# Window attention, causal rotary attention and two gated feed-forward passes, batched

A Trainium2 kernel in raw Bass, and a series of changes to it. Each change is traced through the code, then its result is given.

After `prepare(0)`, a loop over `b` and one unrolled last round each run `feed_forward` stage 0, `attention_b` and `feed_forward` stage 1, while steps of the next batch's window attention ride inside the loop's feed-forward blocks. In `attention_b` the tensor engine writes row scores, the vector engine takes their maxima, and `max_turn`, `max_hi` and `max_lo` turn these into two fp16 halves in `mxh`, which two DMAs per pair of heads carry into rows 64 and 65 of `qs`. Column scores in banks 3 to 5 then go through Exp into one of three `pt` slots. The scalar and vector engines share the columns of the high half `ph`, GPSIMD and the vector engine share the columns of the low half `pl`, and `values` multiplies both by `va`. Counted semaphores order the engines inside a block, and `all_engine_barrier` clears the signals passed to it between blocks.

## The inputs

The reference program's inputs, by name, type and shape:

~~~text
L0_attn_a_x: float32 [4, 512, 256]
L0_attn_a_qkv_w: float32 [16, 48]
L0_attn_a_conv_w0: float32 [8, 1, 3, 3]
L0_attn_a_conv_b0: float32 [8]
L0_attn_a_conv_w1: float32 [8, 1, 3, 3]
L0_attn_a_conv_b1: float32 [8]
L0_attn_a_proj_w: float32 [16, 16]
L0_attn_a_proj_b: float32 [16]
L0_attn_a_ln_w: float32 [16]
L0_attn_a_ln_b: float32 [16]
L0_attn_b_w_qkv: float32 [768, 256]
L0_attn_b_b_qkv: float32 [768]
L0_ffn_gate_W_packed: int32 [2048, 128]
L0_ffn_gate_scales: float32 [2048, 8]
L0_ffn_up_W_packed: int32 [2048, 128]
L0_ffn_up_scales: float32 [2048, 8]
L0_ffn_down_W_packed: int32 [256, 1024]
L0_ffn_down_scales: float32 [256, 64]
~~~

## The kernel

This version passes the check below. Parts that the changes do not touch are left out, as marked.

~~~python
from contextlib import ExitStack
import numpy as np
import concourse.bass as bass
from concourse import mybir
P = 128
B, ROWS, D = 4, 512, 256
RT = ROWS // P
KT = D // P
CH = 16
HCH = CH // 2
WIN = 8
HALVES = D // (WIN * CH)
WG = RT * HALVES
BLK = WIN * HCH
F = 2048
NCH = F // P
QB = 32
NH, HD = 16, 16
HG = P // HD
OW = 64
OUT = 2 * (HD + 1)
PR = 3
EPS = 1e-5
NEG = -1e30
X_EXP = 11
W_EXP = 12
I_EXP = -8
WB_EXP = 6
MAX_EXP = 8
C_ID, C_MQK, C_MKQ, C_COS, C_SIN = 0, 128, 256, 384, 896
C_BOTH = 1408
C_ALL = C_BOTH + OUT
QK_STRIP = {3: (0, 512), 2: (512, 384), 0: (896, 128), 1: (1024, 256)}
KQ_STRIP = {0: (0, 512), 1: (512, 384), 3: (896, 128), 2: (1024, 256)}
STRIPS = 1280
TAKEN = (1, 3, 3, 4)
MATRICES = ("gate", "up", "down")
SIGNALS = """
# ... lines 39 to 57 left out
def program(nc, x, a_qkv_blocks, a_shifted_blocks, a_proj_blocks, a_taps, a_conv_bias, a_proj_w, a_rows,
# ... lines 59 to 61 left out
    ALU = mybir.AluOpType
    ACT = mybir.ActivationFunctionType
    AX = mybir.AxisListType
    ctx = ExitStack()
    with ctx:
        def sb(name, shape, dt=f32):
            return ctx.enter_context(nc.sbuf_tensor(name, shape, dt))
        s = {}
        for name in SIGNALS:
            s[name] = ctx.enter_context(nc.semaphore(name))
# ... lines 72 to 130 left out
        banks = ctx.enter_context(nc.psum_tensor("banks", [P, 8, 512], f32))
        def bank(i, n=1):
            return banks[:, i:i + n, :].rearrange("p a b -> p (a b)")
        def chain(eng, sem):
            count = [0]
            def link(ins):
                count[0] += 1
                ins.then_inc(sem, 1)
                eng.wait_ge(sem, count[0])
            return link
        def ln_gather(dve, link):
            for j in range(RT):
                ins = nc.vector.bn_aggr(mv[:, j, :], stats[:, j, :])
            link(ins)
            nc.vector.tensor_scalar(veps[:], mv[:, :, 1], EPS, 2.0 ** (-2 * X_EXP), ALU.add, ALU.mult
                                    ).then_inc(s["var_ready"], 1)
        def ln_root(pool):
            pool.wait_ge(s["var_ready"], 1)
            nc.gpsimd.tensor_tensor(rstd[:], veps[:], half_neg[:, 0:RT], ALU.pow).then_inc(s["rstd_ready"], 1)
        def ln_apply(dve, src):
            dve.wait_ge(s["rstd_ready"], 1)
            for j in range(RT):
                nc.vector.tensor_scalar(xn[:, j, :], src[:, j, :], mv[:, j, 0:1], rstd[:, j:j + 1],
                                        ALU.subtract, ALU.mult).then_inc(s["xn_ready"], 1)
        def keep_clock(o, count):
            for _ in range(count):
                nc.tensor.matmul(o, w_hi[0][:, 0:P], w_hi[0][:, 0:ROWS], start=True, stop=True)
        def transpose_rows(pe, columns, wait_products):
            keep_clock(bank(0), wait_products)
            for j in range(RT):
                pe.wait_ge(s["xn_ready"], j + 1)
                for kt in range(KT):
                    ins = nc.tensor.transpose(bank(6 + kt)[:, j * P:(j + 1) * P], columns(xn[:, j, :], kt), ident)
            ins.then_inc(s["xt_ready"], 1)
            keep_clock(bank(0), 3)
# ... lines 166 to 179 left out
        R = 3
# ... lines 181 to 188 left out
        LAG = 2
# ... lines 190 to 199 left out
        def window_view(t, br, which=None):
            v = t[:, :, which, :] if which is not None else t.rearrange("p a b c -> p a (b c)")
            v = v.rearrange("p a (b c) -> p a b c", c=HCH)
            return v if br == 0 else v.rearrange("p a b c -> p b a c")
        A_STEPS = 16
# ... lines 205 to 220 left out
        def a_qk_products(pool, br, gs):
            q, k = (window_view(qkv[br], br, w) for w in range(2))
            for g in gs:
                if br:
                    pool.wait_ge(s["a_qk_summed"], g // 2 + 1)
                nc.gpsimd.tensor_tensor(
                    prod[:, g, :].rearrange("p (i j c) -> p i j c", i=WIN, j=WIN),
                    q[:, g].unsqueeze(2).broadcast_to([P, WIN, WIN, HCH]),
                    k[:, g].unsqueeze(1).broadcast_to([P, WIN, WIN, HCH]), ALU.mult
                ).then_inc(s["a_qk_ready"], 1)
        def a_av_products(eng, br, gs, ready):
            v = window_view(qkv[br], br, 2)
            for g in gs:
                if br:
                    eng.wait_ge(s["a_av_summed"], g // 2 + 1)
                (nc.gpsimd if ready == "a_av_ready" else nc.vector).tensor_tensor(
                    prod[:, g, :].rearrange("p (i c j) -> p i c j", i=WIN, j=WIN),
                    score[br][:, g].unsqueeze(2).broadcast_to([P, WIN, HCH, WIN]),
                    v[:, g].rearrange("p j c -> p c j").unsqueeze(1).broadcast_to([P, WIN, HCH, WIN]),
                    ALU.mult).then_inc(s[ready], 1)
# ... lines 241 to 365 left out
        def a_qk_sums(dve, link, br, n):
            dve.wait_ge(s["a_qk_ready"], WG * br + 2 * n + 2)
            nc.vector.tensor_reduce(score[br][:, 2 * n:2 * n + 2].rearrange("p g i j -> p (g i j)"),
                                    prod[:, 2 * n:2 * n + 2].rearrange("p g (s c) -> p (g s) c", c=HCH),
                                    AX.X, ALU.add).then_inc(s["a_qk_summed"], 1)
        def a_score_shift(dve, link, br):
            dve.wait_ge(s["a_qk_summed"], 4 * (br + 1))
            s64 = score[br][:].rearrange("p g i j -> p (g i) j")
            link(nc.vector.tensor_reduce(smx[:], s64, AX.X, ALU.max))
            nc.vector.tensor_tensor(s64, s64, smx[:].unsqueeze(2).broadcast_to([P, WG * WIN, WIN]),
                                    ALU.subtract).then_inc(s["a_score_shifted"], 1)
        def a_prob_sums(dve, link, br):
            dve.wait_ge(s["a_exp2_ready" if br else "a_exp_ready"], 1)
            r = rsum[br][:].rearrange("p g i -> p (g i)")
            link(nc.vector.tensor_reduce(r, score[br][:].rearrange("p g i j -> p (g i) j"), AX.X, ALU.add))
            link(nc.vector.reciprocal(r, r))
        def a_av_sums(dve, link, br, n):
            o = window_view(xbr[br], br)
            dve.wait_ge(s["a_av_ready"], 6 * br + (2, 3, 5, 6)[n])
            if n % 2:
                dve.wait_ge(s["a_av_own_ready"], 2 * br + n // 2 + 1)
            for g in (2 * n, 2 * n + 1):
                ins = nc.vector.tensor_reduce(
                    o[:, g], prod[:, g, :].rearrange("p (i c j) -> p i c j", c=HCH, j=WIN), AX.X, ALU.add)
            ins.then_inc(s["a_av_summed"], 1)
        def a_branch_end(dve, link, br):
            o = window_view(xbr[br], br)
            dve.wait_ge(s["a_av_summed"], 4 * (br + 1))
            link(nc.vector.tensor_tensor(o, o, rsum[br][:].unsqueeze(3).broadcast_to([P, WG, WIN, HCH]), ALU.mult))
            nc.vector.tensor_tensor(o, o, window_view(qkv[br], br, 3), ALU.add).then_inc(s["a_branch_ready"], 1)
        def a_vector(dve, link, stage, i):
            full = [P, RT * CH, CH]
# ... lines 398 to 479 left out
        CODES_AT = {(0, 0): 0, (0, 3): 1, (0, 10): 2}
        BITS_AT = {(0, 1): 0, (0, 4): 1, (0, 12): 2}
        VALUES_AT = {(0, 2): 0, (0, 8): 1, (1, 3): 2}
        SCALE_AT = {(0, 0): 0, (0, 3): 1, (0, 8): 2}
        HIGH_AT = {(0, 2): 0, (0, 8): 1, (1, 3): 2}
        LOW_AT = {(0, 3): 0, (0, 13): 1, (1, 5): 2}
# ... lines 486 to 516 left out
        def prepare(b):
            with nc.Block() as block:
# ... lines 519 to 534 left out
                    def attn_a(dst, src):
                        sp.dma_start(dst, src).then_inc(s["attn_a_weights_in"], 16)
                    def attn_b(dst, src):
                        sp.dma_start(dst, src).then_inc(s["attn_b_weights_in"], 16)
# ... lines 539 to 574 left out
                    def between(at):
                        if at in LOW_AT:
                            m = LOW_AT[at]
                            pool.wait_ge(s["weight_hi_ready"], m + 1)
                            nc.gpsimd.tensor_tensor(w_lo[m][:], wf, w_hi[m][:], ALU.subtract
                                                    ).then_inc(s["weight_lo_ready"], 1)
# ... lines 581 to 596 left out
                def _(act):
                    def between(at):
                        if at in SCALE_AT:
                            m = SCALE_AT[at]
                            act.wait_ge(s["scale_factor_ready"], 1)
                            act.wait_ge(s[MATRICES[m] + "_scale_in"], 16 if m < 2 else 16 * (F // D))
                            nc.scalar.activation(scale[m % 2], scale[m % 2], ACT.Copy, scale=rpow2[:, m:m + 1]
                                                 ).then_inc(s["scale_scaled"], 1)
                        if at in HIGH_AT:
                            m = HIGH_AT[at]
                            act.wait_ge(s["weight_f32_ready"], m + 1)
                            nc.scalar.activation(w_hi[m][:], wf, ACT.Copy).then_inc(s["weight_hi_ready"], 1)
# ... lines 609 to 622 left out
                def _(pe):
                    pe.wait_ge(s["conv_bias_ready"], 1)
                    pe.wait_ge(s["attn_a_weights_in"], 16 * 8)
                    nc.tensor.matmul(bank(0)[:, 0:CH], conv_bias_wide[:], proj[:], start=True, stop=True
                                     ).then_inc(s["conv_bias_projected"], 1)
                    pe.wait_ge(s["consts_in"], 16)
                    pe.wait_ge(s["blocks_ready"], 1)
                    for i in range(A_STEPS):
                        a_tensor(pe, 0, i)
                    pe.wait_ge(s["a_qkv_out"], WG)
                    for i in range(A_STEPS):
                        a_tensor(pe, 1, i)
                @block.vector
                def _(dve):
# ... lines 637 to 657 left out
                    link(nc.vector.tensor_tensor(bd1[:, 3], shifted[:, 0], shifted[:, 1], ALU.add))
                    nc.vector.tensor_tensor(bd1[:, 3], bd1[:, 3], shifted[:, 2], ALU.add
                                            ).then_inc(s["blocks_ready"], 1)
                    for i in range(1, A_STEPS):
                        a_vector(dve, link, 0, i)
                        weights_vector(dve, link, (0, i))
                    dve.wait_ge(s["conv_bias_projected"], 1)
                    link(nc.vector.tensor_tensor(pb_, pb_, bank(0)[:, 0:CH], ALU.add))
                    for rows, w, mean in ((bdp[:], WIN, centre[:]),
                                          (pb_.unsqueeze(1), 1, centre[:, 0:1])):
                        n = rows.shape[0]
                        link(nc.vector.tensor_reduce(mean, rows, AX.X, ALU.add))
                        link(nc.vector.tensor_scalar(mean, mean, -1.0 / CH, None, ALU.mult))
                        link(nc.vector.tensor_tensor(rows, rows, mean.unsqueeze(2).broadcast_to([n, w, CH]), ALU.add))
                    dve.wait_ge(s["consts_in"], 16)
                    nc.vector.tensor_copy(masks[:, 0, :], ident)
# ... lines 674 to 688 left out
        def feed_forward(b, stage, next_b):
            last = stage == 1
            side = next_b is not None
            with nc.Block() as block:
                @block.sync
                def _(sp):
                    if side:
                        a_sync(sp, stage, next_b, True)
                    if last:
                        sp.wait_ge(s["f_done"], RT)
                        sp.dma_start(out[bass.ds(b, 1)].rearrange("o (j p) w -> p (o j) w", p=P), xn
                                     ).then_inc(s["x_out_stored"], 16)
                        if not side:
                            sp.wait_ge(s["x_out_stored"], 16)
                @block.gpsimd
                def _(pool):
                    ln_root(pool)
                    for i in range(NCH):
                        pool.wait_ge(s["inter_hi_ready"], i + 1)
                        if i >= R:
                            pool.wait_ge(s["down_used"], i - R + 1)
                        nc.gpsimd.tensor_tensor(il[i % R], inter[i % R], ih[i % R], ALU.subtract
                                                ).then_inc(s["inter_lo_ready"], 1)
                        if side:
                            a_gpsimd(pool, stage, i)
# ... lines 714 to 718 left out
                    def square(i):
                        act.wait_ge(s["gate_ready"], i + 1)
                        if i >= 2:
                            act.wait_ge(s["cubic_ready"], i - 1)
                        nc.scalar.activation(sq[i % 2], bank(i % 2), ACT.Square, scale=c_sq[:, 0:1]
                                             ).then_inc(s["square_ready"], 1)
# ... lines 725 to 743 left out
                def _(pe):
                    transpose_rows(pe, lambda r, kt: r.rearrange("p (m k) -> p k m", k=KT)[:, kt],
                                   12 if stage == 0 else 6)
                    def hidden(m, i, o):
                        n = 0
                        for w, xx, ready in ((w_hi[m], xh, "xt_evacuated"), (w_lo[m], xh, None),
                                             (w_hi[m], xl, "xt_lo_ready")):
                            for kt in range(KT):
                                if i == m == 0 and ready:
                                    pe.wait_ge(s[ready], kt + 1)
                                c = kt * F + i * P
                                ins = nc.tensor.matmul(o, w[:, c:c + P], xx[:, kt, :],
                                                       start=n == 0, stop=n == 3 * KT - 1)
                                n += 1
                        return ins
                    def down(i):
                        c = i * D
                        pe.wait_ge(s["inter_hi_ready"], i + 1)
                        for n, (w, v) in enumerate(((w_hi[2], ih), (w_lo[2], ih), (w_hi[2], il))):
                            if n == 2:
                                pe.wait_ge(s["inter_lo_ready"], i + 1)
                            for ht in range(KT):
                                ins = nc.tensor.matmul(bank(4 + ht), w[:, c + ht * P:c + (ht + 1) * P], v[i % R],
                                                       start=i == 0 and n == 0, stop=i == NCH - 1 and n == 2)
                        ins.then_inc(s["down_used"], 1)
                    for i in range(NCH + LAG):
# ... lines 770 to 774 left out
                        if i >= LAG:
                            down(i - LAG)
                        if side and i < A_STEPS:
                            a_tensor(pe, stage, i)
                    pe.wait_ge(s["down_out"], 1)
# ... lines 780 to 786 left out
                def _(dve):
                    link = chain(dve, s["dve_chain"])
                    if stage == 0:
                        dve.wait_ge(s["a_back"], 16)
                        for j in range(RT):
                            nc.vector.tensor_tensor(X[:, j], xa[:, j], a_back[:, j], ALU.add
                                                    ).then_inc(s["x_taken"], 1)
                        for j in range(RT):
# ... lines 795 to 801 left out
                    for kt in range(KT):
                        dve.wait_ge(s["xt_evacuated"], kt + 1)
                        nc.vector.tensor_tensor(xl[:, kt, :], bank(6 + kt), xh[:, kt, :], ALU.subtract
                                                ).then_inc(s["xt_lo_ready"], 1)
                    def cubic(i):
                        dve.wait_ge(s["square_ready"], i + 1)
                        if i >= 2:
                            dve.wait_ge(s["tanh_ready"], i - 1)
                        nc.vector.scalar_tensor_tensor(cub[i % 2], sq[i % 2], 1.0, bank(i % 2), ALU.add, ALU.mult
                                                       ).then_inc(s["cubic_ready"], 1)
                    cubic(0)
                    for i in range(NCH):
                        dve.wait_ge(s["tanh_ready"], i + 1)
                        link(nc.vector.scalar_tensor_tensor(gl[i % 2], th[i % 2], 1.0, bank(i % 2),
                                                            ALU.add, ALU.mult))
                        dve.wait_ge(s["up_ready"], i + 1)
                        if i >= R:
# ... lines 819 to 830 left out
                    for j in range(RT):
                        dve.wait_ge(s["down_t_ready"], j + 1)
                        nc.vector.tensor_tensor((xn if last else X)[:, j], X[:, j], bank(j)[:, 0:D], ALU.add
                                                ).then_inc(s["f_done"], 1)
                        if stage == 0 and j:
                            dve.wait_ge(s["f_done"], j)
                            nc.vector.bn_stats(stats[:, j - 1, :], X[:, j - 1, :])
                    if stage == 0:
                        dve.wait_ge(s["f_done"], RT)
                        link(nc.vector.bn_stats(stats[:, RT - 1, :], X[:, RT - 1, :]))
            nc.all_engine_barrier(sems_to_clear=all_signals if stage == 0 or not side else stage_signals)
        arena_at[0] = 0
        qs = part([66, NH, ROWS], f16)
        ks = part([66, NH, ROWS], f16)
        heads_at = arena_at[0]
        qf = part([P, 4, ROWS])
        rsin = part([P, 4, ROWS])
        rh = part([P, 4, ROWS], f16)
        rl = part([P, 4, ROWS], f16)
        vf = part([P, RT, NH, HD])
        arena_at[0] = heads_at
        pt = [part([P, STRIPS]) for _ in range(PR)]
        ph = [part([P, STRIPS], f16) for _ in range(PR)]
        pl = [part([P, STRIPS], f16) for _ in range(PR)]
        ot = [row_memory[:, 2 * RT * D + n * ROWS:2 * RT * D + (n + 1) * ROWS] for n in range(2)]
        nmax = sb("nmax", [P, NH * RT])
        mxh = sb("mxh", [2 * RT, 2, 2, P], f16)
        rec = sb("rec", [P, RT, 2])
        osc = sb("osc", [P, RT, 2, HD])
        ring = 3
        steps = NH + 4
        LEAD = 4
        def act_strips(n):
            return 896 if n < NH - LEAD else 768
        def pool_strips(n):
            return 1152 if n < NH - LEAD else 768
        def max_bank(q):
            return bank(6 + q) if q < 2 else bank(2)[:, 256:]
        def score_base(n):
            return ring * (n % 2) if n < LEAD else 0
        def attention_b():
            with nc.Block() as block:
                @block.sync
                def _(sp):
                    sp.dma_start(ks[64:66], ring_rows).then_inc(s["b_max_row_in"], 16)
                    def spill_out(t):
                        g, which = divmod(t, 2)
                        for lo, src, ready in ((0, rh, "b_hi_ready"), (1, rl, "b_lo_ready")):
                            sp.wait_ge(s[ready], t + 1)
                            sp.dma_start(spill[which, HG * g:HG * g + HG, lo], src[:, t, :]
                                         ).then_inc(s[f"b_spilled{t}"], 16)
                    def stack(t):
                        g, which = divmod(t, 2)
                        heads = slice(HG * g, HG * g + HG)
                        sp.wait_ge(s[f"b_spilled{t}"], 32)
                        stacked = s[f"b_stacked{g}"]
                        both = spill[which, heads].rearrange("n l c r -> (l c) n r")
                        dst = (qs, ks)[which]
                        sp.dma_start(dst[0:2 * HD, heads, :], both).then_inc(stacked, 16)
                        if which:
                            sp.dma_start(dst[2 * HD:4 * HD, heads, :], both).then_inc(stacked, 16)
                        else:
                            for c, lo in ((2, 1), (3, 0)):
                                sp.dma_start(dst[HD * c:HD * c + HD, heads, :],
# ... lines 895 to 904 left out
                    for q in range(NH // 2):
# ... lines 906 to 908 left out
                        for lo in range(2):
                            sp.wait_ge(s["b_max_lo"] if lo else s["b_max_hi"], q + 1)
                            sp.dma_start(qs[64 + lo:65 + lo, 2 * q:2 * q + 2, :].rearrange(
                                "o n (t r) -> o (n t) r", r=P), mxh[:, q % 2, lo, :]).then_inc(max_in, 16)
                @block.gpsimd
                def _(pool):
                    ln_root(pool)
                    for t in range(4):
                        pool.wait_ge(s["b_hi_ready"], t + 1)
                        nc.gpsimd.tensor_tensor(rl[:, t, :], qf[:, t, :], rh[:, t, :], ALU.subtract
                                                ).then_inc(s["b_lo_ready"], 1)
                    pool.wait_ge(s["b_vhi_ready"], 1)
                    nc.gpsimd.tensor_tensor(va[:, :, :, HD:2 * HD], vf, va[:, :, :, 0:HD], ALU.subtract
                                            ).then_inc(s["b_vlo_ready"], 1)
                    for n in range(NH):
                        pool.wait_ge(s["b_phi_ready"], n + 1)
                        if n >= PR:
                            pool.wait_ge(s["b_av_done"], n - PR + 1)
                        pool.wait_ge(s["b_phi_end_ready"], n + 1)
                        nc.gpsimd.tensor_tensor(pl[n % PR][:, 0:pool_strips(n)], pt[n % PR][:, 0:pool_strips(n)],
                                                ph[n % PR][:, 0:pool_strips(n)], ALU.subtract
                                                ).then_inc(s["b_plo_ready"], 1)
                @block.scalar
                def _(act):
                    act.wait_ge(s["xt_ready"], 1)
                    for kt in range(KT):
                        nc.scalar.copy(xh[:, kt, :], bank(6 + kt)).then_inc(s["xt_evacuated"], 1)
                    for t in range(4):
                        act.wait_ge(s["b_rope_ready"], t + 1)
                        nc.scalar.copy(rh[:, t, :], qf[:, t, :]).then_inc(s["b_hi_ready"], 1)
                    act.wait_ge(s["b_v_out"], 1)
                    nc.scalar.copy(va[:, :, :, 0:HD], vf).then_inc(s["b_vhi_ready"], 1)
                    def max_hi(q):
                        act.wait_ge(s["b_max_t_ready"], q + 1)
                        if q >= 2:
                            act.wait_ge(s[f"b_max_in{q % 2}"], 32 * (q // 2))
                        nc.scalar.copy(mxh[:, q % 2, 0, :], max_bank(q)[0:2 * RT, 0:P]
                                       ).then_inc(s["b_max_hi"], 1)
                    max_hi(0)
                    max_hi(1)
                    for n in range(steps):
                        if n % 2 == 0 and 2 <= n and n // 2 + 1 < NH // 2:
                            max_hi(n // 2 + 1)
                        if n < NH:
                            act.wait_ge(s["b_kq_ready"], n + 1)
                            if n >= PR:
                                act.wait_ge(s["b_plo_ready"], n - PR + 1)
                                act.wait_ge(s["b_plo_end_ready"], n - PR + 1)
                            elif n == 0:
                                act.wait_ge(s["b_vlo_ready"], 1)
                                act.wait_ge(s["b_spilled3"], 32)
                            nc.scalar.activation(pt[n % PR], bank(3, 3)[:, 0:STRIPS], ACT.Exp,
                                                 scale=float(HD) ** -0.5).then_inc(s["b_exp_ready"], 1)
                            act.wait_ge(s["b_exp_ready"], n + 1)
                            if n >= PR:
                                act.wait_ge(s["b_av_done"], n - PR + 1)
                            nc.scalar.copy(ph[n % PR][:, 0:act_strips(n)], pt[n % PR][:, 0:act_strips(n)]
                                           ).then_inc(s["b_phi_ready"], 1)
                        if n % 2 == 0 and n >= 4:
                            p = (n - 4) // 2
                            act.wait_ge(s["b_av_done"], 2 * p + 2)
                            if p >= 2:
                                act.wait_ge(s["b_o_t_ready"], p - 1)
                            if p < NH // 2:
                                nc.scalar.copy(ot[p % 2], bank(6 + p % 2)).then_inc(s["b_o_out"], 1)
                @block.tensor
                def _(pe):
                    transpose_rows(pe, lambda r, kt: r[:, kt * P:(kt + 1) * P], 6)
                    def three(o, left, right, wait=False):
                        n = 0
                        for a, b_, ready in ((0, 0, "xt_evacuated"), (1, 0, None), (0, 1, "xt_lo_ready")):
                            for kt in range(KT):
                                if wait and ready:
                                    pe.wait_ge(s[ready], kt + 1)
                                ins = nc.tensor.matmul(o, left(a, kt), right(b_, kt),
                                                       start=n == 0, stop=n == 3 * KT - 1)
                                n += 1
                        return ins
                    for t in range(4):
                        g, which = divmod(t, 2)
                        if t == 3:
# ... lines 990 to 999 left out
                    pe.wait_ge(s["b_rope_sum"], 8)
                    keep_clock(bank(0), 16)
                    pe.wait_ge(s["b_stacked0"], 16 * 5)
                    pe.wait_ge(s["b_rope_ready"], 4)
                    pe.wait_ge(s["b_max_row_in"], 16)
                    def row_scores(n):
                        if n == HG:
                            pe.wait_ge(s["b_stacked1"], 16 * 5)
                        S = bank(score_base(n), ring)
                        for k, (t, (o, w)) in enumerate(QK_STRIP.items()):
                            if n >= 1 and (n >= LEAD or n % 2 == 0 or n == 3):
                                pe.wait_ge(s["b_max_taken"], RT * (n - 1 if n >= LEAD else n - 2) + TAKEN[k])
                            if o >= 1024 and n >= LEAD + 2:
                                pe.wait_ge(s["b_max_lo"], n // 2)
                            nc.tensor.matmul(S[:, o:o + w], qs[0:64, n, t * P:(t + 1) * P], ks[0:64, n, 0:w],
                                             start=True, stop=False, skip_group_check=True)
                            ins = nc.tensor.matmul(S[:, o + w - P:o + w], masks[:, 0, :], masks[:, 1, :],
                                                   start=False, stop=True, skip_group_check=True)
                            if k in (0, 2, 3):
                                ins.then_inc(s["b_qk_ready"], 1)
                    def max_turn(q):
                        pe.wait_ge(s["b_max_scaled"], q + 1)
                        if q >= 3:
                            pe.wait_ge(s["b_max_lo"], q)
                        nc.tensor.transpose(max_bank(q)[0:2 * RT, 0:P],
                                            nmax[:, 2 * RT * q:2 * RT * (q + 1)], ident
                                            ).then_inc(s["b_max_t_ready"], 1)
                    def column_scores(n):
                        if n % 2 == 0:
                            pe.wait_ge(s[f"b_max_in{n // 2 % 2}"], 32 * (n // 4 + 1))
                        if n >= 1:
                            pe.wait_ge(s["b_exp_ready"], n)
                        else:
                            pe.wait_ge(s["b_max_taken"], RT * LEAD)
                        S = bank(3, 3)
                        for t, (o, w) in KQ_STRIP.items():
                            nc.tensor.matmul(S[:, o:o + w], ks[0:66, n, t * P:(t + 1) * P],
                                             qs[0:66, n, t * P:ROWS], start=True, stop=False,
                                             skip_group_check=True)
                            ins = nc.tensor.matmul(S[:, o:o + P], masks[:, 0, :], masks[:, 2, :],
                                                   start=False, stop=True, skip_group_check=True)
                        ins.then_inc(s["b_kq_ready"], 1)
                    def values(n):
                        p, r = divmod(n, 2)
                        if r == 0 and p < 2:
                            pe.wait_ge(s["b_max_lo"], p + 1)
                        if r == 0 and p >= 2:
                            pe.wait_ge(s["b_o_added"], p - 1)
                        pe.wait_ge(s["b_plo_ready"], n + 1)
                        pe.wait_ge(s["b_plo_end_ready"], n + 1)
                        for t in range(RT):
                            o, w = KQ_STRIP[t]
                            for x, part_ in enumerate((ph, pl)):
                                ins = nc.tensor.matmul(bank(6 + p % 2)[OW * r:OW * r + OW, t * P:ROWS],
                                                       va[:, t, n, :], part_[n % PR][:, o:o + w],
                                                       start=t == 0 and x == 0, stop=t == RT - 1 and x == 1,
                                                       skip_group_check=True)
                        ins.then_inc(s["b_av_done"], 1)
                    def turn(p):
                        pe.wait_ge(s["b_o_out"], p + 1)
                        for j in range(RT):
                            ins = nc.tensor.matmul(bank(6 + p % 2)[:, j * OUT:(j + 1) * OUT],
                                                   ot[p % 2][:, j * P:(j + 1) * P], both_parts,
                                                   start=True, stop=True)
                        ins.then_inc(s["b_o_t_ready"], 1)
                    row_scores(0)
                    row_scores(1)
                    row_scores(2)
                    pe.wait_ge(s["b_v_out"], 1)
                    max_turn(0)
                    row_scores(3)
                    max_turn(1)
                    pe.wait_ge(s["b_vlo_ready"], 1)
                    for n in range(steps):
                        if n % 2 == 0 and 2 <= n and n // 2 + 1 < NH // 2:
                            max_turn(n // 2 + 1)
                        if n % 2 and n + LEAD < NH:
                            row_scores(n + LEAD)
                        if n < NH:
                            column_scores(n)
                        if n % 2 == 0 and n + LEAD < NH:
                            row_scores(n + LEAD)
                        if n % 2 and n >= 5:
                            turn((n - 5) // 2)
                        if 0 <= n - 2 < NH:
                            values(n - 2)
                @block.vector
                def _(dve):
                    link = chain(dve, s["dve_chain"])
                    ln_gather(dve, link)
                    ln_apply(dve, X)
                    for kt in range(KT):
                        dve.wait_ge(s["xt_evacuated"], kt + 1)
                        nc.vector.tensor_tensor(xl[:, kt, :], bank(6 + kt), xh[:, kt, :], ALU.subtract
                                                ).then_inc(s["xt_lo_ready"], 1)
                    for t in range(4):
                        g, which = divmod(t, 2)
                        for swap, (dst, table) in enumerate(((qf, cos_t), (rsin, sin_t))):
                            dve.wait_ge(s["b_qk_projected"], 2 * t + swap + 1)
                            nc.vector.scalar_tensor_tensor(dst[:, t, :], bank(2 * (t % 3) + swap),
                                                           bqk[:, which, swap, g:g + 1], table, ALU.add, ALU.mult
                                                           ).then_inc(s["b_rope_sum"], 1)
                        dve.wait_ge(s["b_rope_sum"], 2 * t + 2)
                        nc.vector.tensor_tensor(qf[:, t, :], qf[:, t, :], rsin[:, t, :], ALU.add
                                                ).then_inc(s["b_rope_ready"], 1)
                    dve.wait_ge(s["b_v_ready"], 1)
                    for j in range(RT):
                        ins = nc.vector.scalar_tensor_tensor(
                            vf[:, j],
                            bank(6 + j // 2)[:, (j % 2) * D:(j % 2 + 1) * D].rearrange(
                                "p (n c) -> p n c", c=HD), 2.0 ** -(X_EXP + WB_EXP), bv[:], ALU.mult, ALU.add)
                    ins.then_inc(s["b_v_out"], 1)
                    def maxima(n):
                        for k, (t, (o, w)) in enumerate(QK_STRIP.items()):
                            if k != 2:
                                dve.wait_ge(s["b_qk_ready"], 3 * n + (1, 2, 2, 3)[k])
                            nc.vector.tensor_reduce(nmax[:, RT * n + t:RT * n + t + 1],
                                                    bank(score_base(n), ring)[:, o:o + w], AX.X, ALU.max,
                                                    negate=True).then_inc(s["b_max_taken"], 1)
                        if n % 2:
                            m = nmax[:, RT * (n - 1):RT * (n + 1)]
                            dve.wait_ge(s["b_max_taken"], RT * (n + 1))
                            nc.vector.tensor_scalar(m, m, 2.0 ** -MAX_EXP, None, ALU.mult
                                                    ).then_inc(s["b_max_scaled"], 1)
                    def max_lo(q):
                        dve.wait_ge(s["b_max_hi"], q + 1)
                        if q >= 2:
                            dve.wait_ge(s[f"b_max_in{q % 2}"], 32 * (q // 2))
                        nc.vector.tensor_tensor(mxh[:, q % 2, 1, :], max_bank(q)[0:2 * RT, 0:P],
                                                mxh[:, q % 2, 0, :], ALU.subtract).then_inc(s["b_max_lo"], 1)
                    def split(n):
                        if n >= NH:
                            return
                        dve.wait_ge(s["b_exp_ready"], n + 1)
                        if n >= PR:
                            dve.wait_ge(s["b_av_done"], n - PR + 1)
                        nc.vector.tensor_copy(ph[n % PR][:, act_strips(n):], pt[n % PR][:, act_strips(n):]
                                              ).then_inc(s["b_phi_end_ready"], 1)
                        dve.wait_ge(s["b_phi_end_ready"], n + 1)
                        nc.vector.tensor_tensor(pl[n % PR][:, pool_strips(n):], pt[n % PR][:, pool_strips(n):],
                                                ph[n % PR][:, pool_strips(n):], ALU.subtract
                                                ).then_inc(s["b_plo_end_ready"], 1)
                    def rows_out(n):
                        if n % 2 == 0 or n < 5:
                            return
                        p = (n - 5) // 2
                        dve.wait_ge(s["b_o_t_ready"], p + 1)
                        T = bank(6 + p % 2)[:, 0:RT * OUT].rearrange("p (j r c) -> p j r c", j=RT, r=2)
                        link(nc.vector.reciprocal(rec[:], T[:, :, :, HD]))
                        link(nc.vector.tensor_tensor(osc[:], T[:, :, :, 0:HD],
                                                     rec[:].unsqueeze(3).broadcast_to([P, RT, 2, HD]),
                                                     ALU.mult))
                        xo = X[:, :, 2 * HD * p:2 * HD * (p + 1)].rearrange("p j (r c) -> p j r c", c=HD)
                        nc.vector.tensor_tensor(xo, xo, osc[:], ALU.add).then_inc(s["b_o_added"], 1)
                        dve.wait_ge(s["b_o_added"], p + 1)
                    maxima(0)
                    maxima(1)
                    max_lo(0)
                    maxima(2)
                    maxima(3)
                    max_lo(1)
                    for n in range(steps):
                        if n + LEAD < NH:
                            maxima(n + LEAD)
                        if n + LEAD < NH:
                            split(n)
                            rows_out(n)
                        else:
                            rows_out(n)
                            split(n)
                        if n % 2 and (n + 1) // 2 + 1 < NH // 2:
                            max_lo((n + 1) // 2 + 1)
                    for j in range(RT):
                        ins = nc.vector.bn_stats(stats[:, j, :], X[:, j, :])
                    link(ins)
            nc.all_engine_barrier(sems_to_clear=stage_signals)
        prepare(0)
        with nc.Fori(0, B - 1) as b:
            feed_forward(None, 0, b + 1)
            attention_b()
            feed_forward(b, 1, b + 1)
        feed_forward(None, 0, None)
        attention_b()
        feed_forward(B - 1, 1, None)
def shape_constants():
    c = np.zeros((P, C_ALL), np.float32)
    i = np.arange(P)
    c[i, C_ID + i] = 1
    c[:, C_MQK:C_MQK + P] = np.where(i[None, :] > i[:, None], NEG, 0)
    c[:, C_MKQ:C_MKQ + P] = np.where(i[:, None] > i[None, :], NEG, 0)
    for r in range(2):
        n = np.arange(HD)
        c[OW * r + n, C_BOTH + r * (HD + 1) + n] = 1
        c[OW * r + HD + n, C_BOTH + r * (HD + 1) + n] = 1
        c[OW * r + 2 * HD, C_BOTH + r * (HD + 1) + HD] = 1
    inv = (1.0 / np.float32(10000.0) ** (np.arange(0, HD, 2, dtype=np.float32) / np.float32(HD))).astype(np.float32)
    angle = (np.arange(ROWS, dtype=np.float32)[None, :] * inv[i % (HD // 2)][:, None]).astype(np.float32)
# ... lines 1197 to 1199 left out
    c[:, C_SIN:C_SIN + ROWS] = np.sin(angle.astype(np.float64)).astype(np.float32) * sign * back
    return c
def kernel(**inputs):
    import concourse.bacc as bacc
# ... lines 1204 to 1238 left out
    aps = [nc.dram_tensor(f"in_{n}", v.shape, mybir.dt.from_np(v.dtype), kind="ExternalInput").ap()
           for n, v in arrays.items()]
    scratch = nc.dram_tensor("scratch", (CH, ROWS * CH), mybir.dt.float32, kind="Internal").ap()
    spill = nc.dram_tensor("spill", (2, NH, 2, HD, ROWS), mybir.dt.float16, kind="Internal").ap()
    out = nc.dram_tensor("out_dram", (B, ROWS, D), mybir.dt.float32, kind="ExternalOutput").ap()
    program(nc, *aps, scratch, spill, out)
    r = run_bass_kernel_spmd(nc, [{f"in_{n}": v for n, v in arrays.items()}], core_ids=[0])
    return r.results[0]["out_dram"]
~~~

## The check

Each version is built for the chip and then run in the instruction-level simulator with its race detector on. The run must end, and the outputs must be finite and agree with the reference within bounds. A version can fail by a data race (a PSUM bank conflict among them), a semaphore race, a deadlock, NaN or inf, wrong values, a read of memory that it has not written, or a refusal by the build. The simulator fills memory that was never written with NaN and refuses most reads of bytes that still belong to an earlier tile.

## Change 1, to the kernel above

~~~diff
--- before.py
+++ after.py
@@ -861,9 +861,9 @@
         steps = NH + 4
         LEAD = 4
         def act_strips(n):
-            return 896 if n < NH - LEAD else 768
+            return 896 if n < NH - LEAD else 1024
         def pool_strips(n):
-            return 1152 if n < NH - LEAD else 768
+            return 1152 if n < NH - LEAD else 1024
         def max_bank(q):
             return bank(6 + q) if q < 2 else bank(2)[:, 256:]
         def score_base(n):
~~~

The change moves the tail value of `act_strips` and `pool_strips` from 768 to 1024, giving the scalar engine and GPSIMD more columns and the vector engine fewer. Two things are to be checked: whether every column of `ph` and `pl` is written exactly once per head and before its readers, and whether `b_av_done` orders reuse of each slot when the split points shift between heads.

Heads 0 to 11 keep `ph` parted at 896 and `pl` at 1152; heads 12 to 15 part both at 1024. The two writers of each buffer use one function as end and start, so together they fill 0 to 1280 once. GPSIMD waits for `b_phi_ready` and `b_phi_end_ready` of `n + 1`, which covers both parts of `ph`. The vector subtract starts at `pool_strips(n)`, never below `act_strips(n)`, so of `ph` it reads only columns the vector engine copied, after its own `b_phi_end_ready` wait. `values(n)` waits for `b_plo_ready` and `b_plo_end_ready` of `n + 1`.

Head 12 takes slot 0 from head 9. The scalar engine now writes `ph` columns 896 to 1023, formerly the vector engine's, and the vector engine writes `pl` columns 1024 to 1151, formerly GPSIMD's. All three writers wait for `b_av_done` of 10. That increment sits on the last matmul of `values(9)`, issued after both `pl` parts of head 9 were counted, and the Trainium skill's TensorE page has matmuls complete in program order. Heads 13 and 14 wait for 11 and 12 likewise.

Verdict: it passes the check.

Result: the version passed the check.

## Change 2, on top of change 1

~~~diff
--- before.py
+++ after.py
@@ -861,9 +861,9 @@
         steps = NH + 4
         LEAD = 4
         def act_strips(n):
-            return 896 if n < NH - LEAD else 1024
+            return 896 if n < NH - LEAD else 896
         def pool_strips(n):
-            return 1152 if n < NH - LEAD else 1024
+            return 1152 if n < NH - LEAD else 896
         def max_bank(q):
             return bank(6 + q) if q < 2 else bank(2)[:, 256:]
         def score_base(n):
@@ -1079,6 +1079,8 @@
                             column_scores(n)
                         if n % 2 == 0 and n + LEAD < NH:
                             row_scores(n + LEAD)
+                        if NH - LEAD < n < NH + 2:
+                            keep_clock(bank(0), 5)
                         if n % 2 and n >= 5:
                             turn((n - 5) // 2)
                         if 0 <= n - 2 < NH:
~~~

The change lowers both tail split points from 1024 to 896 and issues five `keep_clock` matmuls on `bank(0)` in tensor-engine steps 13 to 17. Two things are to be checked: whether all `maxima` reads of `bank(0)` are complete before the first of these matmuls, and whether the `ph` and `pl` parts still cover all `STRIPS` columns with each reader waiting on its writer.

Row scores use `bank(0, 3)` from head 4 on, and `row_scores(15)` is issued in tensor step 11. `maxima(15)` reads them, waits for `b_max_taken` of 64, which is all four reductions of all sixteen heads, and only then scales, raising `b_max_scaled` to 8. `max_turn(7)` waits for that 8 in tensor step 12. The condition `NH - LEAD < n < NH + 2` first holds at 13, later on the same queue. After that `max_bank` is in bank 2, column scores use banks 3 to 5, and `values` and `turn` use banks 6 and 7. Nothing reads what the 25 matmuls leave.

Heads 12 to 15 now part both `ph` and `pl` at 896: the scalar engine and GPSIMD take 0 to 895, the vector engine 896 to 1279, together 1280. GPSIMD waits for `b_phi_ready`, the vector subtract for `b_phi_end_ready`, and `values` for both `pl` counts. For head 12 the vector engine takes `pl` columns 896 to 1151 that GPSIMD wrote for head 9; its `b_av_done` wait of 10 follows `values(9)`, which waited for `b_plo_ready` of 10.

Verdict: it passes the check.

Result: the version passed the check.

## Change 3, on top of change 2

~~~diff
--- before.py
+++ after.py
@@ -947,8 +947,6 @@
                     max_hi(0)
                     max_hi(1)
                     for n in range(steps):
-                        if n % 2 == 0 and 2 <= n and n // 2 + 1 < NH // 2:
-                            max_hi(n // 2 + 1)
                         if n < NH:
                             act.wait_ge(s["b_kq_ready"], n + 1)
                             if n >= PR:
@@ -959,6 +957,8 @@
                                 act.wait_ge(s["b_spilled3"], 32)
                             nc.scalar.activation(pt[n % PR], bank(3, 3)[:, 0:STRIPS], ACT.Exp,
                                                  scale=float(HD) ** -0.5).then_inc(s["b_exp_ready"], 1)
+                            if n % 2 and (n + 1) // 2 + 1 < NH // 2:
+                                max_hi((n + 1) // 2 + 1)
                             act.wait_ge(s["b_exp_ready"], n + 1)
                             if n >= PR:
                                 act.wait_ge(s["b_av_done"], n - PR + 1)
@@ -1080,7 +1080,7 @@
                         if n % 2 == 0 and n + LEAD < NH:
                             row_scores(n + LEAD)
                         if NH - LEAD < n < NH + 2:
-                            keep_clock(bank(0), 5)
+                            keep_clock(bank(0), 3)
                         if n % 2 and n >= 5:
                             turn((n - 5) // 2)
                         if 0 <= n - 2 < NH:
~~~

The change moves `max_hi` from the start of even steps to just after the Exp of the preceding odd step, and cuts the tail `keep_clock` count from five to three. Two things are to be checked: whether `max_turn` can raise `b_max_t_ready` while the scalar engine still withholds that step's `b_phi_ready`, and whether each `q` fills its `mxh` slot once, after `b_max_in` frees it.

After Exp of odd head `n`, the scalar engine stops in `max_hi(q)` with `q = (n + 1) // 2 + 1`, having posted `b_phi_ready` only up to `n`. Take `n = 11`, `q = 7`. `max_turn(7)` opens tensor step 12, before `values(10)`. Step 11 ends with `values(9)`, whose `b_plo_ready` of 10 needs `b_phi_ready` of 10, already posted. `max_turn(7)` waits for `b_max_scaled` of 8, from `maxima(15)` at the head of vector step 11, and `b_max_lo` of 7, from vector step 9 after `max_hi(6)` in scalar step 9. The vector engine reaches step 11 through `split(10)`, which needs `b_exp_ready` of 11 and `b_av_done` of 8. None of these needs the withheld twelfth `b_phi_ready`. The same distances hold at each odd step from 1, with fewer waits in the first steps.

`max_hi(0)` and `max_hi(1)` stand before the loop, and odd steps 1 to 11 give `q` from 2 to 7, so each of eight runs once. Each pair raises its `b_max_in` by 32 through two DMAs. `q = 2` waits for 32 on `b_max_in0`, and `q = 7` for 96 on `b_max_in1`, after pairs 1, 3 and 5. A slot is rewritten only after its copies have landed.

Verdict: it passes the check.

Result: the version passed the check.

## Change 4, on top of change 2

~~~diff
--- before.py
+++ after.py
@@ -1079,8 +1079,6 @@
                             column_scores(n)
                         if n % 2 == 0 and n + LEAD < NH:
                             row_scores(n + LEAD)
-                        if NH - LEAD < n < NH + 2:
-                            keep_clock(bank(0), 5)
                         if n % 2 and n >= 5:
                             turn((n - 5) // 2)
                         if 0 <= n - 2 < NH:
@@ -1163,12 +1161,27 @@
                     for n in range(steps):
                         if n + LEAD < NH:
                             maxima(n + LEAD)
-                        if n + LEAD < NH:
-                            split(n)
-                            rows_out(n)
-                        else:
-                            rows_out(n)
-                            split(n)
+                        if n < NH:
+                            dve.wait_ge(s["b_exp_ready"], n + 1)
+                            if n >= PR:
+                                dve.wait_ge(s["b_av_done"], n - PR + 1)
+                            nc.vector.tensor_copy(ph[n % PR][:, act_strips(n):], pt[n % PR][:, act_strips(n):]
+                                                  ).then_inc(s["b_phi_end_ready"], 1)
+                            dve.wait_ge(s["b_phi_end_ready"], n + 1)
+                            nc.vector.tensor_tensor(pl[n % PR][:, pool_strips(n):], pt[n % PR][:, pool_strips(n):],
+                                                    ph[n % PR][:, pool_strips(n):], ALU.subtract
+                                                    ).then_inc(s["b_plo_end_ready"], 1)
+                        if n % 2 and n >= 5:
+                            p = (n - 5) // 2
+                            dve.wait_ge(s["b_o_t_ready"], p + 1)
+                            T = bank(6 + p % 2)[:, 0:RT * OUT].rearrange("p (j r c) -> p j r c", j=RT, r=2)
+                            link(nc.vector.reciprocal(rec[:], T[:, :, :, HD]))
+                            link(nc.vector.tensor_tensor(osc[:], T[:, :, :, 0:HD],
+                                                         rec[:].unsqueeze(3).broadcast_to([P, RT, 2, HD]),
+                                                         ALU.mult))
+                            xo = X[:, :, 2 * HD * p:2 * HD * (p + 1)].rearrange("p j (r c) -> p j r c", c=HD)
+                            nc.vector.tensor_tensor(xo, xo, osc[:], ALU.add).then_inc(s["b_o_added"], 1)
+                            dve.wait_ge(s["b_o_added"], p + 1)
                         if n % 2 and (n + 1) // 2 + 1 < NH // 2:
                             max_lo((n + 1) // 2 + 1)
                     for j in range(RT):
~~~

The change removes the tail `keep_clock` calls, writes `split` and `rows_out` inline in the vector loop, and puts the split before the rows in every step. Two things are to be checked: whether the tail order leaves no cycle among the waits on `b_exp_ready`, `b_av_done` and `b_o_added`, and whether the inlined conditions keep every increment of `b_phi_end_ready`, `b_plo_end_ready` and `b_o_added`.

Steps 12 and 14 have no rows and steps 16 to 19 no split, so only vector steps 13 and 15 change order. At 13 the split waits for `b_exp_ready` of 14 and `b_av_done` of 11. Exp 13 needs `column_scores(13)` in tensor step 13. The eleventh `b_av_done` is `values(10)` in step 12, which asks `b_o_added` for 4, given by vector step 11. At 15 the split waits for 16 and 13. Exp 15 needs `column_scores(15)` at the start of tensor step 15, behind `values(12)`, which gives the thirteenth `b_av_done`. `values(12)` in tensor step 14 asks `b_o_added` for 5, given by the `p = 4` rows at vector step 13, and `b_plo_end_ready` for 13, given at step 12. `values(14)` in tensor step 16 asks for 6, after the `p = 5` rows of step 15. No split waits for rows placed behind it, so no cycle closes.

`if n < NH` admits steps 0 to 15: sixteen increments each of `b_phi_end_ready` and `b_plo_end_ready`, and `values(15)` asks for 16. `if n % 2 and n >= 5` admits 5, 7 and so on to 19: eight increments of `b_o_added`, matching the last wait, `p + 1 = 8`.

Verdict: it passes the check.

Result: the version passed the check.
